# A change to a kernel

A Trainium2 kernel in raw Bass. Each change is traced through the code before it is run; then its result is given, and at the end why.

## The inputs

From the reference program:

~~~python
kernel_name = 'mk_conv_preact_d2_conv_nchw64_r2_238195'
~~~

The reference program's inputs, by name, type and shape:

~~~text
x: float32 [4, 32, 128, 128]
L0_conv_W_in: float32 [255, 32]
L0_conv_W_dw: float32 [85, 1, 3, 3]
L0_conv_fft_weight: float32 [85, 1, 1, 8, 5]
L0_conv_W_out: float32 [32, 85]
L1_conv_W_in: float32 [255, 32]
L1_conv_W_dw: float32 [85, 1, 3, 3]
L1_conv_fft_weight: float32 [85, 1, 1, 8, 5]
L1_conv_W_out: float32 [32, 85]
~~~

## The kernel

This version passes the check below. Parts that the changes do not touch are left out, as marked.

~~~python
from contextlib import ExitStack
import numpy as np
import concourse.bass as bass
import concourse.mybir as mybir
F32 = mybir.dt.float32
F16 = mybir.dt.float16
I32 = mybir.dt.int32
ALU = mybir.AluOpType
ACT = mybir.ActivationFunctionType
AX = mybir.AxisListType
LAYERS = 2
B, C, H, W = 4, 32, 128, 128
HID = 85
P = 8
Q = 4
BW = W // Q
TH, TW = 16, 8
PIX = TH * TW
STRIPS = BW // TW
TPS = H // TH
TPI = STRIPS * TPS
LT = B * TPI
TILES = LAYERS * LT
ALL = LAYERS * B * STRIPS
SC = (H + 2) * TW
SW = H * TW
IW = H * BW
GC = Q * HID
XS = 16.0
WS = 32.0
BS = 256.0
US = 1 / 128
SS = XS * WS
EPS = 1e-5
HI, LO = 0, 1
LEAD = 2
DRAIN = 3
# ... lines 38 to 43 stand in the diff
KH = P * (P // 2 + 1)
A, BB, T = range(3)
KINDS = 3
GROUPS = [((HI, 0, HI), (HI, 1, HI)),
          ((HI, 0, LO), (HI, 1, LO)),
          ((LO, 0, HI), (LO, 1, HI)),
          ((HI, -1, HI), (HI, -1, LO))]
PASSES = [(A, -1), (A, 0), (A, 1), (BB, -1), (BB, 0), (BB, 1), (T, -1)]
NPASS = len(PASSES)
# ... lines 53 to 60 left out
PIECES = ((0, 72), (72, H))
# ... lines 62 to 72 left out
def build(nc, x_in, edges_in, w_raw, w_fft, w_out, waves, squares, fold, sums, y_out):
    ctx = ExitStack()
    with ctx:
        def sb(name, shape, dt=F32):
            return ctx.enter_context(nc.sbuf_tensor(name, shape, dt))
        def sem(name):
            return ctx.enter_context(nc.semaphore(name))
        x = sb("x", [128, B, H, BW])
        edge1 = sb("edge1", [128, B, 2, H])
        out_edge = sb("out_edge", [128, H])
        xn = sb("xn", [128, H, TW + 2])
        parts = [sb(f"parts{i}", [128, 2, 3, SC], F16) for i in range(2)]
        stack = [sb(f"stack{i}", [128, KINDS, Q, SC], F16) for i in range(2)]
        yo = [sb(f"yo{i}", [128, SW]) for i in range(2)]
        edge = [yo[0][:, :].rearrange("p (b s h) -> p b s h", b=B, s=2), edge1]
        waves_sb = sb("waves", [128, 2, 128], F16)
        bas, inv = waves_sb[:, 0, :], waves_sb[:, 1, :]
        id16 = sb("id16", [128, 128], F16)
# ... lines 91 to 101 stand in the diff
        vl = sb("vl", [128, 9, HID], F16)
        wh = sb("wh", [128, 3 * HID], F16)
        wl = sb("wl", [128, 3 * HID], F16)
        amax = sb("amax", [128, LAYERS, 3])
        top = sb("top", [3, LAYERS])
        spread = sb("spread", [3, LAYERS, 3])
        tops = sb("tops", [128, LAYERS, 2])
        p2 = sb("p2", [128, LAYERS, 2])
        ip2 = sb("ip2", [128, LAYERS, 2])
# ... lines 111 to 117 stand in the diff
        gathered = sb("gathered", [128, Q, 2 * STRIPS * 6])
        apart = gathered
        inside = sb("inside", [128, 2])
        mv = sb("mv", [128, len(STATS), 2])
        ve = sb("ve", [128, 1])
        power = sb("power", [128, 1])
        nr = sb("nr", [128, 3])
        rstd = sb("rstd", [128, len(STATS)])
        rstd_edge = sb("rstd_edge", [128, len(STATS), 2])
        table = sb("table", [128, 1])
        xt = sb("xt", [128, PAIR, 2, 128], F16)
        xf = sb("xf", [128, 2, 2, GROUP * 128], F16)
        xs = sb("xs", [3 * C, HELD, Q, GROUP * 128], F16)
        g = sb("g", [128, 2, GC])
        y32 = sb("y32", [128, 2, GC])
        yh = sb("yh", [128, 2, GC], F16)
# ... lines 134 to 144 stand in the diff
        s_id = sem("s_id")
        s_waves = sem("s_waves")
# ... lines 147 to 152 stand in the diff
        s_x1 = sem("s_x1")
        s_rows = {strip: sem(f"s_rows{strip}") for strip in ROWS_BESIDE}
        s_edge_in = [sem(f"s_edge_in{i}") for i in range(2)]
        s_zero = sem("s_zero")
        s_amax = sem("s_amax")
        s_turned = sem("s_turned")
        s_spread = sem("s_spread")
        s_top = sem("s_top")
        s_fold = sem("s_fold")
# ... lines 162 to 189 left out
        s_stk = [[sem(f"s_stk_{kind}{i}") for kind in ("pairs", "thirds")] for i in range(2)]
        s_act_thirds = [sem(f"s_act_thirds{i}") for i in range(2)]
        s_first = [[[sem(f"s_first_{by}_{kind}_{i}") for kind in ("pairs", "thirds")] for by in ("sp", "pool", "act")]
                   for i in range(len(PIECES))]
        s_id16 = sem("s_id16")
        s_xt_made = sem("s_xt_made")
        s_xt = sem("s_xt")
        s_dft = sem("s_dft")
        s_xfh = sem("s_xfh")
# ... lines 199 to 204 stand in the diff
        s_yl = sem("s_yl")
        s_gate = sem("s_gate")
# ... lines 207 to 213 stand in the diff
        s_out = [sem(f"s_out{i}") for i in range(2)]
        block = ctx.enter_context(nc.Block())
        def need(eng, semaphore, value):
            if value > 0:
                eng.wait_ge(semaphore, value)
        def steps():
            return range(-LEAD, TILES + DRAIN)
        def live(i, offset):
            return 0 <= i + offset < TILES
        def layer(tile):
            return tile // LT
# ... lines 225 to 234 left out
        def load_pair(eng, strip, load, loaded, a=0, z=SC):
            k, q = load
            (part, dx, _), (part2, dx2, _) = GROUPS[k]
            src = parts[strip % 2][C * q:C * q + C, part, dx + 1:dx2 + 2, a:z]
            if dx2 == dx:
                src = src.broadcast_to([C, 2, z - a])
            eng.dma_start(stack[strip % 2][C * k:C * k + C, A:BB + 1, q, a:z], src).then_inc(loaded, 16)
        def load_third(eng, strip, load, loaded, a=0, z=SC):
            k, q = load
            z = min(z, SC - TW * k)
            eng.dma_start(stack[strip % 2][C * k:C * k + C, T, q, a:z],
                          parts[strip % 2][C * q:C * q + C, LO, 0, a + TW * k:z + TW * k]).then_inc(loaded, 16)
        def load_strip(eng, strip):
            need(eng, s_s, (strip - 1) * TPS)
# ... lines 249 to 270 left out
        def load_rows(sp, strip, n):
            if n in ROWS_BESIDE.get(strip, {}):
                b, part = ROWS_BESIDE[strip][n]
                rows = H // (2 * STRIPS)
                sp.dma_start(x[:, b, rows * part:rows * part + rows, :].rearrange("p r w -> p (r w)"),
                             x_in[:, b * IW + rows * BW * part:b * IW + rows * BW * (part + 1)]).then_inc(s_rows[strip], 16)
        def send(sp, e):
            l, b = STATS[e]
            sp.wait_ge(s_st, e + 1 - JOINED)
            sp.dma_start(sums[e], st[l][:, :, :].rearrange("p a b -> p (a b)")).then_inc(s_sent, 16)
        def gather(sp, e):
            sp.wait_ge(s_sent, 16 * (e + 1 - JOINED))
            sp.wait_ge(s_mv, e)
            for q in range(Q):
                sp.dma_start(gathered[C * q:C * q + C, :, :],
# ... lines 286 to 288 left out
        def load_piece(eng, piece, by):
            (hi, lo, thirds), loaded = FIRST_LOADS[piece][by], s_first[piece][by]
            first, last = PIECES[piece]
            a, z = (TW * (1 + first) if first else 0), (TW * (1 + last) if last < H else SC)
# ... lines 293 to 306 left out
            for load in thirds:
                load_third(eng, 0, load, loaded[1], a - 2 * TW if a else 0, z - 2 * TW if z < SC else SC)
# ... lines 309 to 314 left out
        def loads_at(h, q):
            return {2: (3, 4, 4, 5), 3: (6, 7, 7, 8)}[h][q] if h < 4 else GROUP * h - 7 + q
        turning = {turns_at(p): p for p in range(2, PAIRS)}
        transforming = {transforms_at(p): p for p in range(2, PAIRS)}
        leaving = {leaves_at(h): h for h in range(1, GROUPS_OF_TILES)}
        leaving_high = {leaves_at(h) - (1 if h >= 4 else 0): h for h in range(1, GROUPS_OF_TILES)}
# ... lines 321 to 333 left out
        def load_row(eng, h, q, k, loaded):
            need(eng, s_z, GROUP * (h - HELD + 1))
            eng.wait_ge((s_xfh, s_xfl)[SPECTRA[k]], h + 1)
            eng.dma_start(xs[C * k:C * k + C, h % HELD, q, :],
                          xf[C * q:C * q + C, h % 2, SPECTRA[k], :]).then_inc(loaded, 16)
        def load_spectrum(eng, h, q, loaded):
            for k in range(3):
                load_row(eng, h, q, k, loaded)
        def store(sp, strip):
            at = (strip - B * STRIPS) * SW
            sp.wait_ge(s_res, (strip + 1) * TPS // OUT)
            sp.dma_start(y_out[:, at:at + SW], yo[strip % 2][:, :]).then_inc(s_out[strip % 2], 16)
        @block.sync
        def _(sp):
            for k in range(STRIPS):
                rows = H // STRIPS
                sp.dma_start(x[:, 0, rows * k:rows * k + rows, :].rearrange("p r w -> p (r w)"),
                             x_in[:, rows * BW * k:rows * BW * (k + 1)]).then_inc(s_x0[k], 16)
            sp.dma_start(raw[0][:, :], w_raw[0]).then_inc(s_w[0], 16)
# ... lines 353 to 359 stand in the diff
            for piece in range(len(PIECES)):
                load_piece(sp, piece, 0)
            for q in (0, 1):
                load_spectrum(sp, 1, q, s_xs_first[1][0])
            for strip in range(1, ALL):
                load_strip(sp, strip)
                if strip == 1:
                    sp.dma_start(edge[0][:, 1:B, :, :], edges_in[:, 1:B, :, :]).then_inc(s_edge_in[1], 16)
                if strip >= B * STRIPS + 2:
                    store(sp, strip - 2)
            for strip in (ALL - 2, ALL - 1):
                store(sp, strip)
            for parity in s_out:
                sp.wait_ge(parity, 16 * B * STRIPS // 2)
        @block.tensor
        def _(pe):
            mm = nc.tensor.matmul
            pe.wait_ge(s_id, 16)
            def weights(l, turned, folded):
                pe.wait_ge(s_amax, l + 1)
                nc.tensor.transpose(turned, amax[:, l, :], id32).then_inc(s_turned, 1)
                if l == 0:
                    pe.wait_ge(s_fold_in, 16)
                mm(folded, fold_sb[:, :], fft[l][:, :], start=True, stop=True).then_inc(s_fold, 1)
            def spread_out(l, everywhere):
                pe.wait_ge(s_spread, l + 1)
                mm(everywhere, ones[:, :], spread[:, l, :], start=True, stop=True).then_inc(s_top, 1)
            def join(e):
                pe.wait_ge(s_apart, e + 1)
                mm(ps_o[:, 0:Q * 2 * STRIPS * 6], same, apart[:, :, :].rearrange("p q n -> p (q n)"),
                   start=True, stop=True).then_inc(s_joined, 1)
            join(0)
# ... lines 392 to 402 stand in the diff
                need(pe, s_xt, p if p != 1 else 0)
                bank = ps_s[1] if p == 1 else ps_xt
                for j in range(PAIR):
                    at = TW + PIX * ((PAIR * p + j) % TPS)
                    for part in (HI, LO):
                        col = 128 * (2 * j + part)
                        m = mm(bank[:, col:col + 128], parts[strip % 2][:, part, 1, at:at + PIX], id16[:, :],
                               start=True, stop=True)
                m.then_inc(s_xt_made, 1)
            def transform(p):
                pe.wait_ge(s_xt, p + 1)
                if p % 2 == 0:
                    need(pe, s_xfl, p // 2)
                turned_pixels = xts[1] if p == 1 else xt
                for j in range(PAIR):
                    out = ps_x[:, 128 * ((PAIR * p + j) % GROUP):128 * ((PAIR * p + j) % GROUP) + 128]
                    mm(out, turned_pixels[:, j, HI, :], bas, start=True, stop=False)
                    m = mm(out, turned_pixels[:, j, LO, :], bas, start=False, stop=True)
# ... lines 421 to 427 left out
            def pixels(kind, i, q, dy, rows=128):
                at = TW * (1 + TH * (i % TPS) + dy)
                return stack[(i // TPS) % 2][0:rows, kind, q, at:at + PIX]
            def conv(i, q):
                w = cw[layer(i)]
                for m, (kind, dy) in enumerate(PASSES):
                    rows = 3 * C if kind == T else 128
                    mm(ps_s[i % 2][:, HID * q:HID * (q + 1)], pixels(kind, i, q, dy, rows), w[0:rows, m, :],
                       start=(q == 0 and m == 0), stop=False)
            def gate(i, bands):
                for q in bands:
                    t = mm(ps_g[:, HID * q:HID * (q + 1)], pixels(A, i, q, 0), pw[layer(i)][:, 1, :],
                           start=(q == 0), stop=(q == Q - 1))
                return t
            def spectra_loaded(h):
                if h == 0:
                    for by in range(2):
                        pe.wait_ge(s_xs_first[0][by], 16 * len(FIRST_SPECTRA[by]))
                elif h == 1:
# ... lines 447 to 453 stand in the diff
                    for by, loads in enumerate(FIRST_LOADS[tile // (TPS // 2)]):
                        need(pe, s_first[tile // (TPS // 2)][by][kind], count(loads, kind))
                elif kind == 0:
                    strip_stacked(pe, strip)
            def begins(tile):
                return tile % TPS == 0 or tile == TPS // 2
            def conv_begins(i):
                if begins(i):
                    stacks_loaded(i, 0)
                    stacks_loaded(i, 1)
                if i % LT == 0:
                    pe.wait_ge(s_projection, PROJECTIONS * (layer(i) + 1))
                    pe.wait_ge(s_taps, TAPS * (layer(i) + 1))
            for i in steps():
                if i > 0 and live(i, 0):
# ... lines 469 to 482 stand in the diff
                if i == 8:
                    spread_out(1, everywhere[1])
                if i == 13:
                    pe.wait_ge(s_res, 2)
                    join(1)
                if live(i, -6) and i % OUT == 2:
                    tile = i - 6
                    k = tile % (2 * OUT)
                    if tile == OUT:
                        pe.wait_ge(s_weff, LAYERS)
                    if tile == 2 * OUT:
# ... lines 494 to 502 stand in the diff
                    gate(i, range(Q // 2))
                    if i > 0:
                        conv(i, 1)
                if i in turning and i >= 0:
                    turn(turning[i])
                if live(i, 0):
                    gate(i, range(Q // 2, Q)).then_inc(s_gate, 1)
                    conv(i, 2)
                    conv(i, 3)
                if live(i, 2):
                    if (i + 2) % LT == 0:
                        pe.wait_ge(s_projection, PROJECTIONS * (layer(i + 2) + 1))
                        pe.wait_ge(s_weff, layer(i + 2) + 1)
                    if (i + 2) % GROUP == 0:
                        spectra_loaded((i + 2) // GROUP)
                    need(pe, s_y, i + 2)
                    col = 128 * ((i + 2) % GROUP)
                    for q in range(Q):
                        z = mm(ps_z[:, HID * q:HID * (q + 1)], xs[:, (i + 2) // GROUP % HELD, q, col:col + 128],
                               pw[layer(i + 2)][0:3 * C, 0, :], start=(q == 0), stop=(q == Q - 1))
# ... lines 523 to 531 left out
                if live(i, 0):
                    s, k = ps_s[i % 2], i % 2
                    need(pe, s_yh, i + 1)
                    mm(s[:, 0:GC], inv, yh[:, k, :], start=False, stop=False)
                    need(pe, s_yl, i + 1)
                    mm(s[:, 0:GC], inv, yl[:, k, :], start=False, stop=True).then_inc(s_s, 1)
        @block.scalar
        def _(act):
# ... lines 540 to 542 left out
            def hi_of_projection(l):
                act.wait_ge(s_scaled, l + 1)
                need(act, s_projection, PROJECTIONS * l)
                need(act, s_wl, l)
                nc.scalar.activation(wh[:, :], win[l], ACT.Copy).then_inc(s_wh, 1)
            def hi_of_taps(l):
                act.wait_ge(s_merged, l + 1)
                need(act, s_taps, TAPS * l)
                need(act, s_vl, l)
                nc.scalar.activation(vh[:, :, :].rearrange("p t o -> p (t o)"), wdw[l], ACT.Copy).then_inc(s_vh, 1)
            def rows(group):
                return slice(C * group, C * group + C)
            def projection(l, k):
# ... lines 556 to 558 left out
                nc.scalar.activation(pw[l][rows(k), :, :], w[rows(k), HID:3 * HID].rearrange("p (a o) -> p a o", a=2),
                                     ACT.Copy).then_inc(s_projection, 1)
            def taps(l, kind, k):
# ... lines 562 to 564 left out
                nc.scalar.activation(cw[l][rows(k), 3 * kind:3 * kind + 3, :], (vh, vl)[part][rows(k), dx + 1::3, :],
                                     ACT.Copy).then_inc(s_taps, 1)
            def third(l, k):
                act.wait_ge(s_vh, l + 1)
                nc.scalar.activation(cw[l][rows(k), 6, :], vh[rows(k), 3 * k, :], ACT.Copy).then_inc(s_taps, 1)
# ... lines 570 to 576 left out
            def hi(strip, dx, rows):
                nc.scalar.activation(
                    parts[strip % 2][:, HI, 1 + dx, TW:TW + SW].rearrange("p (r w) -> p r w", w=TW)[:, rows],
                    xn[:, rows, 1 + dx:1 + dx + TW], ACT.Copy).then_inc(s_xh, 1)
            def hi_part(strip, dx):
# ... lines 582 to 585 left out
                hi(strip, dx, slice(0, H))
            act.wait_ge(s_table, 1)
            nc.scalar.activation(table[:, :], table[:, :], ACT.Gelu)
            act.wait_ge(s_zero, 4 + LAYERS)
            def turned_over(p):
                act.wait_ge(s_xt_made, p + 1)
                need(act, s_dft, p if p != 1 else 0)
                nc.scalar.activation((xts[1] if p == 1 else xt[:, :, :, :]).rearrange("p a b n -> p (a b n)"),
                                     (ps_s[1] if p == 1 else ps_xt)[:, :], ACT.Copy).then_inc(s_xt, 1)
            def hi_of_spectrum(h):
                act.wait_ge(s_dft, 2 * h + 2)
                if h in (2, 3):
# ... lines 598 to 604 stand in the diff
            hi(0, ORDER[1], slice(*PIECES[0]))
            turned_over(0)
            turned_over(1)
            hi_of_projection(0)
            hi_of_spectrum(0)
            hi(0, ORDER[2], slice(*PIECES[0]))
            act.wait_ge(s_xn, 4)
            hi(0, ORDER[0], slice(*PIECES[1]))
            hi_of_taps(0)
            for n in range(PROJECTIONS):
                placing(0, n)
            for n in (6, 11, 12, 13, 10):
                placing(0, n)
            load_piece(act, 0, 2)
            hi(0, ORDER[1], slice(*PIECES[1]))
            hi(0, ORDER[2], slice(*PIECES[1]))
# ... lines 621 to 634 stand in the diff
                    turned_over(turning[i])
                if live(i, 2):
                    need(act, s_y, i + 3)
                    need(act, s_s, i + 1)
                    nc.scalar.activation(yh[:, i % 2, :], y32[:, i % 2, :], ACT.Copy).then_inc(s_yh, 1)
                if i == -1:
                    turned_over(turning[i])
                if i < 0:
                    for dx in (ORDER[0:1], ORDER[1:])[i + LEAD]:
                        hi_part(1, dx)
                strip, mine = staged(i, {1: 1, 3: 3, 5: 5}, {2: 1, 3: 3, 5: 5})
# ... lines 646 to 651 stand in the diff
                    need(act, s_s, (strip - 1) * TPS)
                    for load in THIRDS_BY_ACT[i % TPS]:
                        load_third(act, strip, load, s_act_thirds[strip % 2])
                if i == 37:
                    hi_of_projection(1)
                if i == 46:
                    hi_of_taps(1)
                if 70 <= i <= 119 and i % TPS in (TPS - 2, TPS - 1):
                    placing(1, 2 * ((i + 2) // TPS - 9) + (i % TPS == TPS - 1))
        @block.gpsimd
        def _(pool):
# ... lines 663 to 668 left out
            def edge_out(b, side):
                strip = STRIPS * b + (STRIPS - 1) * side
                pool.wait_ge(s_res, (strip + 1) * TPS // OUT)
                need(pool, s_edge, 16 * (2 * b + side))
                nc.gpsimd.tensor_copy(out_edge[:, :], x[:, b, :, (BW - 1) * side]).then_inc(s_out_edge, 1)
            def edge_across(b, side):
                pool.wait_ge(s_out_edge, 2 * b + side + 1)
                if side:
                    dst, src = edge[1][C:128, b, 0, :], out_edge[0:128 - C, :]
                else:
                    pool.wait_ge(s_cleared, 1)
                    dst, src = edge[1][0:128 - C, b, 1, :], out_edge[C:128, :]
                pool.dma_start(dst, src).then_inc(s_edge, 16)
            root(0)
            for piece in range(len(PIECES)):
                load_piece(pool, piece, 1)
            for i in steps():
                if i == 0:
# ... lines 687 to 693 stand in the diff
                    k = i % 2
                    need(pool, s_s, i + 1)
                    need(pool, s_yh, i + 3)
                    nc.gpsimd.tensor_tensor(yl[:, k, :], y32[:, k, :], yh[:, k, :], ALU.subtract).then_inc(s_yl, 1)
                for e, at in AGGREGATING.items():
                    if i == at:
                        root(e)
                strip = (i - 4) // TPS - 1
                if 0 <= strip < B * STRIPS and strip % STRIPS in (0, STRIPS - 1):
# ... lines 703 to 707 left out
        @block.vector
        def _(dve):
            links = [0]
            v = nc.vector
            def link(ins):
                links[0] += 1
                ins.then_inc(s_chain, 1)
                dve.wait_ge(s_chain, links[0])
            def maxima(l):
                dve.wait_ge(s_w[l], 32)
                for k, (rows, w) in enumerate(((128, win[l]), (128, wdw[l]), (KH, fft[l][:, :]))):
                    last = v.tensor_reduce(amax[0:rows, l, k:k + 1], w, AX.X, ALU.max, apply_absolute_value=True)
                last.then_inc(s_amax, 1)
            def turned_maxima(l):
                dve.wait_ge(s_turned, l + 1)
                dve.wait_ge(s_fold, l + 1)
                link(v.tensor_reduce(top[:, l:l + 1], turned[l], AX.X, ALU.max))
                dve.wait_ge(s_id, 16)
                v.tensor_scalar(spread[:, l, :], squares_sb[0:3, 0, 0:3], top[:, l:l + 1], None, ALU.mult).then_inc(s_spread, 1)
            def scales(l):
                dve.wait_ge(s_top, l + 1)
                every = everywhere[l]
                v.tensor_scalar(tops[:, l, 0:1], every[:, 0:1], 1e-30, None, ALU.max)
                link(v.tensor_reduce(tops[:, l, 1:2], every[:, 1:3], AX.X, ALU.max))
                link(v.tensor_scalar(tops[:, l, 1:2], tops[:, l, 1:2], 1e-30, None, ALU.max))
                link(v.tensor_scalar(p2[:, l, :].bitcast(I32), tops[:, l, :].bitcast(I32), 0x7F800000, None,
# ... lines 734 to 740 stand in the diff
                taps = wdw[l].rearrange("p (t o) -> p t o", t=9)
                dve.wait_ge(s_scaled, l + 1)
                v.scalar_tensor_tensor(taps, taps, ip2[:, l, 1:2],
                                       win[l][:, None, 0:HID].broadcast_to([128, 9, HID]),
                                       ALU.mult, ALU.mult).then_inc(s_merged, 1)
            def lo_of_projection(l):
                dve.wait_ge(s_wh, l + 1)
                need(dve, s_projection, PROJECTIONS * l)
                v.tensor_tensor(wl[:, :], win[l], wh[:, :], ALU.subtract).then_inc(s_wl, 1)
            def lo_of_taps(l):
                dve.wait_ge(s_vh, l + 1)
                need(dve, s_taps, TAPS * l)
                v.tensor_tensor(vl[:, :, :], wdw[l].rearrange("p (t o) -> p t o", t=9), vh[:, :, :],
                                ALU.subtract).then_inc(s_vl, 1)
            def spectrum(l):
                dve.wait_ge(s_fold, l + 1)
                v.tensor_scalar(weff[l][:, :], folded[l], ip2[:, l, 1:2], 1.0 / (BS * BS * US),
                                ALU.mult, ALU.mult).then_inc(s_weff, 1)
            def first_taps():
                dve.wait_ge(s_vl, 1)
                for part, groups in ((vh, slice(0, 3 * C)), (vl, slice(C, 2 * C))):
                    last = v.tensor_copy(cw[0][groups, 0:6, :].rearrange("p (k t) o -> p k t o", k=2),
                                         part[groups, :, :].rearrange("p (t d) o -> p d t o", d=3)[:, 1:3, :, :])
                    if part is vh:
                        link(last)
                last.then_inc(s_taps, 6)
            def image_stats(b, n):
                rows = H // (2 * STRIPS)
                if b == 0:
                    dve.wait_ge(s_x0[n // 2], 16)
                elif b == 1:
                    need(dve, s_x1, 16 if n == 0 else 0)
# ... lines 773 to 781 left out
                last = v.bn_stats(st[0][:, n, :], x[:, b, rows * n:rows * n + rows, :].rearrange("p r w -> p (r w)"))
                if n == 2 * STRIPS - 1:
                    if b < JOINED:
                        link(last)
                    else:
                        last.then_inc(s_st, 1)
            def part_bands(b):
                need(dve, s_joined, b)
                v.tensor_tensor(apart[:, :, :],
                                st[0][:, :, :].rearrange("p a b -> p (a b)")[:, None, :].broadcast_to([128, Q, 2 * STRIPS * 6]),
                                own[:, :, None].broadcast_to([128, Q, 2 * STRIPS * 6]), ALU.mult).then_inc(s_apart, 1)
            def half_stats(strip, h):
# ... lines 794 to 797 left out
                last = v.bn_stats(st[1][:, 2 * k + h, :], x[:, b, row:row + H // 2, TW * k:TW * k + TW])
                if h == 1 and k == STRIPS - 1:
                    last.then_inc(s_st, 1)
            def aggregate(e):
                if e < JOINED:
                    dve.wait_ge(s_joined, e + 1)
                    v.bn_aggr(mv[:, e, :], ps_o[:, 0:Q * 2 * STRIPS * 6]).then_inc(s_mv, 1)
# ... lines 805 to 807 left out
            def variance(e):
                dve.wait_ge(s_mv, e + 1)
                v.tensor_scalar(ve[:, :], mv[:, e, 1:2], EPS, None, ALU.add).then_inc(s_var, 1)
            def refine(e):
                dve.wait_ge(s_root, e + 1)
                v.tensor_scalar(nr[:, 1:2], nr[:, 0:1], nr[:, 0:1], ve[:, 0:1], ALU.mult, ALU.mult).then_inc(s_nr1, 1)
            def refine_more(e):
                dve.wait_ge(s_nr1, e + 1)
                v.tensor_scalar(nr[:, 2:3], nr[:, 1:2], -0.5, 1.5, ALU.mult, ALU.add).then_inc(s_nr2, 1)
            def inverse_root(e):
                dve.wait_ge(s_nr2, e + 1)
                v.tensor_scalar(rstd[:, e:e + 1], nr[:, 2:3], nr[:, 0:1], XS, ALU.mult, ALU.mult).then_inc(s_rstd, 1)
            def edge_root(e):
                dve.wait_ge(s_rstd, e + 1)
                v.tensor_scalar(rstd_edge[:, e, :], inside[:, :], rstd[:, e:e + 1], None, ALU.mult).then_inc(s_norm, 1)
            NORMALIZING = [(aggregate, variance), (refine, refine_more), (inverse_root, edge_root)]
            def normalize(strip, rows):
                l, b, k = place(strip)
                e = STATS.index((l, b))
                left, right = (1 if k == 0 else 0), TW + (1 if k == STRIPS - 1 else 2)
                v.tensor_scalar(xn[:, rows, left:right], x[:, b, rows, TW * k + left - 1:TW * k + right - 1],
                                mv[:, e, 0:1], rstd[:, e:e + 1], ALU.subtract, ALU.mult).then_inc(s_xn, 1)
                if k in (0, STRIPS - 1):
# ... lines 831 to 835 left out
                    v.tensor_scalar(xn[:, rows, (TW + 1) * side], edge[l][:, b, side, rows],
                                    mv[:, e, 0:1], rstd_edge[:, e, side:side + 1],
                                    ALU.subtract, ALU.mult).then_inc(s_xn, 1)
            def norm(strip):
# ... lines 840 to 842 left out
                normalize(strip, slice(0, H))
            def norm_piece(piece):
                dve.wait_ge(s_norm, 1)
                normalize(0, slice(*PIECES[piece]))
            def lo(strip, dx, rows):
                part = parts[strip % 2][:, :, 1 + dx, TW:TW + SW].rearrange("p a (r w) -> p a r w", w=TW)
                v.tensor_tensor(part[:, LO, rows], xn[:, rows, 1 + dx:1 + dx + TW], part[:, HI, rows],
                                ALU.subtract).then_inc(s_xl, 1)
            def lo_part(strip, dx):
                dve.wait_ge(s_xn, norms(strip))
                dve.wait_ge(s_xh, splits(strip, ORDER.index(dx)))
                lo(strip, dx, slice(0, H))
            def lo_piece(piece, *shifts):
                dve.wait_ge(s_xn, 2 * piece + 2)
                for dx in shifts:
                    dve.wait_ge(s_xh, len(ORDER) * piece + ORDER.index(dx) + 1)
                    lo(0, dx, slice(*PIECES[piece]))
            def lo_of_spectrum(h):
                dve.wait_ge(s_xfh, h + 1)
                v.scalar_tensor_tensor(xf[:, h % 2, 1, :], ps_x[:, :], US, xf[:, h % 2, 0, :],
# ... lines 863 to 868 stand in the diff
                v.memset(parts[i][:, :, :, SC - TW:SC], 0.0).then_inc(s_zero, 1)
            for l in range(LAYERS):
                v.memset(pw[l][:, :, :], 0.0).then_inc(s_zero, 1)
            link(v.memset(inside[:, :], 1.0))
            v.memset(inside[0:C, 0:1], 0.0)
            v.memset(inside[128 - C:128, 1:2], 0.0)
            link(v.memset(own[:, :], 0.0))
            for q in range(Q):
                last = v.memset(own[C * q:C * q + C, q:q + 1], 1.0)
            link(last)
            dve.wait_ge(s_id, 16)
            v.tensor_copy(id16[:, :], id32).then_inc(s_id16, 1)
# ... lines 881 to 899 left out
            lo_of_spectrum(0)
            lo_piece(0, ORDER[2])
            lo_piece(1, ORDER[0])
            spectrum(0)
            lo_of_taps(0)
            first_taps()
            for i in steps():
                if live(i, -1):
# ... lines 908 to 914 stand in the diff
                    strip, mine = staged(i, {0: 0, 2: 2, 4: 4, 6: 6}, {1: 0, 3: 2, 4: 4, 6: 6})
                    for part in mine:
                        if part == 0:
                            if strip != STRIPS:
                                norm(strip)
                        else:
                            lo_part(strip, ORDER[part // 2 - 1])
                if i == 0:
                    lo_part(1, ORDER[2])
                if i >= 0:
                    split_beside()
                if i == (STRIPS - 2) * TPS:
                    norm(STRIPS)
                if live(i, 2):
                    k = i % 2
                    need(dve, s_z, i + 3)
                    need(dve, s_yl, i + 1)
                    v.tensor_tensor(y32[:, k, :].rearrange("p (q o) -> p q o", q=Q),
# ... lines 933 to 938 stand in the diff
                    row = TH * (tile % TPS)
                    need(dve, s_o, tile // OUT + 1)
                    if l == LAYERS - 1 and tile % TPS == 0:
# ... lines 942 to 950 stand in the diff
                if i == -2:
                    lo_piece(1, *ORDER[1:])
                    norm(1)
                if i == -1:
                    lo_part(1, ORDER[0])
                    lo_part(1, ORDER[1])
                if i == 2:
                    maxima(1)
# ... lines 959 to 975 left out
def fourier():
    yy, xx = np.meshgrid(np.arange(P), np.arange(P), indexing="ij")
    values, heights, sources, seen = [], [], [], set()
    for kh in range(P):
        for kw in range(P // 2 + 1):
# ... lines 981 to 984 left out
            theta = 2 * np.pi * (kh * yy + kw * xx) / P
            src = [(kh, kw), mirror] if kw in (0, P // 2) else [(kh, kw)]
            if mirror == (kh, kw):
                values.append(np.cos(theta))
                heights.append(1 / P)
                sources.append(src[:1])
            else:
                for wave in (np.cos(theta), np.sin(theta)):
                    values.append(wave)
                    heights.append(np.sqrt(2) / P)
                    sources.append(src)
    assert len(values) == P * P
    return [v.reshape(-1) for v in values], heights, sources
def constants():
    values, heights, sources = fourier()
    full = np.zeros((2, PIX, PIX))
    fold = np.zeros((KH, 128))
    for n, (wave, height, src) in enumerate(zip(values, heights, sources)):
        size = np.abs(wave)
        if ((size > 0.1) & (size < 0.9)).any():
            scales = ((1393 / 32, 985 / 32), (1970 / 32, 1393 / 32))
        else:
            scales = ((float(np.float16(BS * height)), 0.0),) * 2
        for way, (one, root) in enumerate(scales):
            held = np.sign(wave) * np.where(size > 0.9, one, np.where(size > 0.1, root, 0.0))
            for half in range(2):
                for p in range(P * P):
                    full[way, (half * P + p // P) * TW + p % P, half * P * P + n] = held[p]
        for kh, kw in src:
            fold[kh * (P // 2 + 1) + kw, [n, P * P + n]] += (BS * height) ** 2 / (scales[0][0] * scales[1][0]) / len(src)
    assert (full == full.astype(np.float16)).all()
    return {"waves": np.stack([full[0], full[1].T], 1).astype(np.float16),
            "squares": np.stack([np.eye(128), np.tile(np.eye(C), (Q, Q))], 1).astype(np.float32),
            "fold": fold.astype(np.float32)}
def kernel(**inputs):
    import concourse.bacc as bacc
    from concourse.bass_utils import run_bass_kernel_spmd
    x = np.asarray(inputs["x"]).reshape(B, C, H, Q, BW).transpose(3, 1, 0, 2, 4)
    edges = np.zeros((Q, C, B, 2, H), x.dtype)
    edges[1:, :, :, 0] = x[:-1, ..., -1]
    edges[:-1, :, :, 1] = x[1:, ..., 0]
    arrays = {"x": np.ascontiguousarray(x).reshape(Q * C, B * IW), "edges": edges.reshape(Q * C, B, 2, H)}
    for l in range(LAYERS):
        raw = {k: np.asarray(inputs[f"L{l}_conv_{k}"]) for k in ("W_in", "W_dw", "fft_weight", "W_out")}
        w_in = np.tile(raw["W_in"].T, (Q, 1))
# ... lines 1030 to 1036 stand in the diff
          for k, a in arrays.items()}
    y = nc.dram_tensor("out_y", (Q * C, B * IW), F32, kind="ExternalOutput").ap()
    sums = [nc.dram_tensor(f"sums{e}", (128, 2 * STRIPS * 6), F32, kind="Internal").ap() for e in range(len(STATS))]
    per_layer = [[ap[f"{k}{l}"] for l in range(LAYERS)] for k in ("w_raw", "w_fft", "w_out")]
    build(nc, ap["x"], ap["edges"], *per_layer, ap["waves"], ap["squares"], ap["fold"], sums, y)
    got = run_bass_kernel_spmd(nc, [{"in_" + k: a for k, a in arrays.items()}], core_ids=[0])
    y = got.results[0]["out_y"].reshape(Q, C, B, STRIPS, H, TW)
    return np.ascontiguousarray(y.transpose(2, 1, 4, 0, 3, 5)).reshape(B, C, H, W)
~~~

## The check

Each version is built for the chip and then run in the instruction-level simulator with its race detector on. The run must end, and the outputs must be finite and agree with the reference within bounds. A version can fail by a data race, a semaphore race, a deadlock, NaN or inf, wrong values, a read of memory that it has not written, or a refusal by the build. The simulator fills memory that was never written with NaN and refuses most reads of bytes that still belong to an earlier tile.

## Change 1, to the kernel above

~~~diff
--- before.py
+++ after.py
@@ -38,6 +38,8 @@
 WARM = (2, 20)
 OUT = 4
 PAIR, GROUP = 2, 4
+BLOCK = 32
+BLOCKS = -(-HID // BLOCK)
 HELD = 3
 PAIRS, GROUPS_OF_TILES = TILES // PAIR, TILES // GROUP
 SPECTRA = (0, 0, 1)
@@ -91,11 +93,11 @@
         squares_sb = sb("squares_sb", [128, 2, 128])
         id32, same = squares_sb[:, 0, :], squares_sb[:, 1, :]
         own = sb("own", [128, Q])
-        turned_results = sb("turned_results", [128, 2 * OUT * Q * 128])
+        turned_results = sb("turned_results", [128, 2 * OUT * Q * BLOCKS * BLOCK])
         raw = [turned_results[:, 0:12 * HID], yo[1][:, 0:12 * HID]]
-        last = turned_results[0:KH, (2 * OUT - 1) * Q * 128:]
+        last = turned_results[0:KH, (2 * OUT - 1) * Q * BLOCKS * BLOCK:]
         fold_sb, fft = last[:, 0:128], [last[:, 128 + HID * i:128 + HID * (i + 1)] for i in range(LAYERS)]
-        ones = turned_results[0:3, (2 * OUT - 1) * Q * 128 + 384:2 * OUT * Q * 128]
+        ones = sb("ones", [3, 128])
         win = [r[:, 0:3 * HID] for r in raw]
         wdw = [r[:, 3 * HID:] for r in raw]
         vh = sb("vh", [128, 9, HID], F16)
@@ -111,7 +113,7 @@
         cw = [sb(f"cw{i}", [128, NPASS, HID], F16) for i in range(LAYERS)]
         pw = [sb(f"pw{i}", [128, 2, HID], F16) for i in range(LAYERS)]
         weff = [sb(f"weff{i}", [128, HID]) for i in range(LAYERS)]
-        wo = [sb(f"wo{i}", [HID, C]) for i in range(LAYERS)]
+        wo = [sb(f"wo{i}", [128, BLOCKS, C]) for i in range(LAYERS)]
         gsc = [sb(f"gsc{i}", [128, 1]) for i in range(LAYERS)]
         osc = [sb(f"osc{i}", [128, 1]) for i in range(LAYERS)]
         st = [sb(f"st{i}", [128, 2 * STRIPS, 6]) for i in range(LAYERS)]
@@ -134,11 +136,14 @@
         yl = sb("yl", [128, 2, GC], F16)
         xts = [xt, yh[:, :, :].rearrange("p k o -> p (k o)")[:, 0:PAIR * 2 * 128].rearrange(
             "p (a b n) -> p a b n", a=PAIR, b=2)]
-        ft = turned_results[0:HID, :].rearrange("p (t q n) -> p t q n", q=Q, n=128)
+        f = sb("f", [128, 2, Q, BLOCKS * BLOCK])
+        ft = turned_results[:, :].rearrange("p (t q b n) -> p t q b n", q=Q, b=BLOCKS, n=BLOCK)
         def bank(name):
             return ctx.enter_context(nc.psum_tensor(name, [128, 512], F32))
         ps_s = [bank("ps_s0"), bank("ps_s1")]
-        ps_xt, ps_x, ps_g, ps_z, ps_ft, ps_o = (bank(n) for n in ("ps_xt", "ps_x", "ps_g", "ps_z", "ps_ft", "ps_o"))
+        ps_xt, ps_x, ps_g, ps_z = (bank(n) for n in ("ps_xt", "ps_x", "ps_g", "ps_z"))
+        ps_os = [bank("ps_o0"), bank("ps_o1")]
+        ps_o = ps_os[0]
         turned = [ps_g[0:3, 0:128], ps_o[0:3, 0:128]]
         folded = [ps_z[:, 8:8 + HID], ps_o[:, 128:128 + HID]]
         everywhere = [ps_z[:, 0:3], ps_o[:, 256:259]]
@@ -147,6 +152,7 @@
         s_fold_in = sem("s_fold_in")
         s_w = [sem(f"s_w{i}") for i in range(LAYERS)]
         s_wo = sem("s_wo")
+        s_wo_scaled = sem("s_wo_scaled")
         s_x0 = [sem(f"s_x0_{i}") for i in range(STRIPS)]
         s_apart = sem("s_apart")
         s_joined = sem("s_joined")
@@ -199,6 +205,7 @@
         s_xfl = sem("s_xfl")
         s_xs_first = [[sem(f"s_xs_first_{by}_{h}") for by in ("sp", "pool")] for h in range(2)]
         s_xs = [sem(f"s_xs{i}") for i in range(HELD)]
+        s_xs_act = [sem(f"s_xs_act{i}") for i in range(HELD)]
         s_z = sem("s_z")
         s_y = sem("s_y")
         s_yh = sem("s_yh")
@@ -207,7 +214,6 @@
         s_gelu = sem("s_gelu")
         s_s = sem("s_s")
         s_f = sem("s_f")
-        s_ftp = sem("s_ftp")
         s_ft = sem("s_ft")
         s_o = sem("s_o")
         s_res = sem("s_res")
@@ -353,7 +359,7 @@
             sp.dma_start(edge[0][:, 0, :, :], edges_in[:, 0, :, :]).then_inc(s_edge_in[0], 16)
             sp.dma_start(waves_sb[:, :, :], waves).then_inc(s_waves, 16)
             for l in range(LAYERS):
-                sp.dma_start(wo[l][:, :], w_out[l]).then_inc(s_wo, 16)
+                sp.dma_start(wo[l][:, :, :], w_out[l]).then_inc(s_wo, 16)
             sp.dma_start(raw[1][:, :], w_raw[1]).then_inc(s_w[1], 16)
             sp.dma_start(fft[1][:, :], w_fft[1]).then_inc(s_w[1], 16)
             sp.dma_start(x[:, 1, :, :].rearrange("p r w -> p (r w)"), x_in[:, IW:2 * IW]).then_inc(s_x1, 16)
@@ -392,11 +398,10 @@
             weights(0, turned[0], folded[0])
             spread_out(0, everywhere[0])
             pe.wait_ge(s_waves, 16)
-            pe.wait_ge(s_wo, 16 * LAYERS)
             pe.wait_ge(s_id16, 1)
             def warm(n):
                 for _ in range(n):
-                    mm(ps_ft[:, 0:256], bas, waves_sb[:, :, :].rearrange("p a n -> p (a n)"), start=True, stop=True)
+                    mm(ps_os[1][:, 0:256], bas, waves_sb[:, :, :].rearrange("p a n -> p (a n)"), start=True, stop=True)
             def turn(p):
                 strip = PAIR * p // TPS
                 pe.wait_ge(s_xl, (1 if p < 2 else 1 + len(ORDER)) if strip == 0 else splits(strip, 0))
@@ -447,7 +452,8 @@
                     for by in range(2):
                         pe.wait_ge(s_xs_first[1][by], 16 * 2 * 3)
                 else:
-                    pe.wait_ge(s_xs[h % HELD], 16 * 3 * Q * ((h - 2) // HELD + 1))
+                    pe.wait_ge(s_xs[h % HELD], 16 * 3 * (Q - 1) * ((h - 2) // HELD + 1))
+                    pe.wait_ge(s_xs_act[h % HELD], 16 * 3 * ((h - 2) // HELD + 1))
             def stacks_loaded(tile, kind):
                 strip = tile // TPS
                 if strip == 0:
@@ -469,14 +475,6 @@
                     need(pe, s_f, i - 1)
                     conv_begins(i)
                     conv(i, 0)
-                if live(i, -2):
-                    k = i % 2
-                    need(pe, s_f, i - 1)
-                    need(pe, s_ft, i - 2)
-                    for q in range(Q):
-                        t = nc.tensor.transpose(ps_ft[0:HID, q * 128:(q + 1) * 128],
-                                                g[:, k, HID * q:HID * (q + 1)], id32)
-                    t.then_inc(s_ftp, 1)
                 if i == 7:
                     pe.wait_ge(s_res, 1)
                     weights(1, turned[1], folded[1])
@@ -494,9 +492,17 @@
                         pe.wait_ge(s_mv, JOINED)
                     need(pe, s_ft, tile + OUT)
                     need(pe, s_res, tile // OUT)
-                    for q in range(Q):
-                        o = mm(ps_o[C * q:C * q + C, :], wo[layer(tile)][:, :], ft[:, k:k + OUT, q, :],
-                               start=True, stop=True)
+                    if tile % LT == 0:
+                        pe.wait_ge(s_wo_scaled, layer(tile) + 1)
+                    for n in range(2):
+                        for block in range(BLOCKS):
+                            for half in range(2):
+                                rows = slice(BLOCK * (2 * half + n), BLOCK * (2 * half + n + 1))
+                                out = ps_os[half][:, 0:OUT * 2 * BLOCK].rearrange("p (t n x) -> p t n x", n=2, x=BLOCK)
+                                for q in range(Q):
+                                    o = mm(out[C * q:C * q + C, :, n, :], wo[layer(tile)][rows, block, :],
+                                           ft[rows, k:k + OUT, q, block, :],
+                                           start=(block == 0), stop=(block == BLOCKS - 1))
                     o.then_inc(s_o, 1)
                 if live(i, 0):
                     need(pe, s_gelu, i)
@@ -598,7 +604,8 @@
                     for by in range(2):
                         act.wait_ge(s_xs_first[h - 2][by], 16 * (len(FIRST_SPECTRA[by]) if h == 2 else 2 * 3))
                 elif h > 3:
-                    act.wait_ge(s_xs[(h - 2) % HELD], 16 * 3 * Q * ((h - 4) // HELD + 1))
+                    act.wait_ge(s_xs[(h - 2) % HELD], 16 * 3 * (Q - 1) * ((h - 4) // HELD + 1))
+                    act.wait_ge(s_xs_act[(h - 2) % HELD], 16 * 3 * ((h - 4) // HELD + 1))
                 nc.scalar.activation(xf[:, h % 2, 0, :], ps_x[:, :], ACT.Copy, scale=US).then_inc(s_xfh, 1)
             act.wait_ge(s_xn, 2)
             hi(0, ORDER[0], slice(*PIECES[0]))
@@ -621,14 +628,9 @@
             for i in steps():
                 if i in leaving_high:
                     hi_of_spectrum(leaving_high[i])
-                if live(i, -2):
-                    need(act, s_ftp, i - 1)
-                    need(act, s_o, (i - 2 - 2 * OUT) // OUT + 1)
-                    nc.scalar.activation(ft[:, (i - 2) % (2 * OUT), :, :].rearrange("p q n -> p (q n)"), ps_ft[0:HID, 0:Q * 128],
-                                         ACT.Copy).then_inc(s_ft, 1)
                 if live(i, 0):
                     need(act, s_gate, i + 1)
-                    need(act, s_ftp, i - 1)
+                    need(act, s_f, i - 1)
                     nc.scalar.activation(g[:, i % 2, :], ps_g[:, 0:GC], ACT.Gelu,
                                          scale=gsc[layer(i)][:, 0:1]).then_inc(s_gelu, 1)
                 if i in turning and i != -1:
@@ -646,6 +648,9 @@
                 if i >= 0:
                     for part in mine:
                         hi_part(strip, ORDER[part // 2])
+                for h in range(2, GROUPS_OF_TILES):
+                    if loads_at(h, Q - 1) == i:
+                        load_spectrum(act, h, Q - 1, s_xs_act[h % HELD])
                 strip = i // TPS + 1
                 if i >= 0 and i % TPS in THIRDS_BY_ACT and strip < ALL:
                     act.wait_ge(s_xl, splits(strip, ORDER.index(-1)))
@@ -687,7 +692,7 @@
                     for q in (2, 3):
                         load_spectrum(pool, 1, q, s_xs_first[1][1])
                 for h in range((i + 4) // GROUP, (i + 7) // GROUP + 1):
-                    for q in range(Q):
+                    for q in range(Q - 1):
                         if 2 <= h < GROUPS_OF_TILES and loads_at(h, q) == i:
                             load_spectrum(pool, h, q, s_xs[h % HELD])
                 if live(i, 2):
@@ -734,7 +739,10 @@
                                      ALU.bitwise_and))
                 link(v.reciprocal(ip2[:, l, :], p2[:, l, :]))
                 v.tensor_scalar(gsc[l][:, :], p2[:, l, 0:1], 1.0 / SS, None, ALU.mult)
-                v.tensor_scalar(osc[l][:, :], p2[:, l, 0:1], p2[:, l, 1:2], 1.0 / SS, ALU.mult, ALU.mult)
+                link(v.tensor_scalar(osc[l][:, :], p2[:, l, 0:1], p2[:, l, 1:2], 1.0 / SS, ALU.mult, ALU.mult))
+                dve.wait_ge(s_wo, 16 * LAYERS)
+                v.tensor_scalar(wo[l][:, :, :].rearrange("p b c -> p (b c)"), wo[l][:, :, :].rearrange("p b c -> p (b c)"),
+                                osc[l][:, 0:1], None, ALU.mult).then_inc(s_wo_scaled, 1)
             def scale(l):
                 v.tensor_scalar(win[l], win[l], ip2[:, l, 0:1], WS, ALU.mult, ALU.mult).then_inc(s_scaled, 1)
             def merge(l):
@@ -863,6 +871,7 @@
                                        ALU.mult, ALU.subtract).then_inc(s_xfl, 1)
             v.memset(table[:, :], 0.0).then_inc(s_table, 1)
             v.memset(ones[:, :], 1.0)
+            v.memset(f[:, :, :, HID:], 0.0)
             link(v.memset(amax[:, :, :], 0.0))
             for i in range(2):
                 v.memset(parts[i][:, :, :, 0:TW], 0.0).then_inc(s_zero, 1)
@@ -908,7 +917,8 @@
                     k = (i - 1) % 2
                     need(dve, s_s, i)
                     need(dve, s_gelu, i)
-                    v.tensor_tensor(g[:, k, :], ps_s[k][:, 0:GC], g[:, k, :], ALU.mult).then_inc(s_f, 1)
+                    v.tensor_tensor(f[:, k, :, 0:HID], ps_s[k][:, 0:GC].rearrange("p (q o) -> p q o", q=Q),
+                                    g[:, k, :].rearrange("p (q o) -> p q o", q=Q), ALU.mult).then_inc(s_f, 1)
                 if i in leaving:
                     lo_of_spectrum(leaving[i])
                 def split_beside():
@@ -933,6 +943,11 @@
                                     ps_z[:, 0:GC].rearrange("p (q o) -> p q o", q=Q),
                                     weff[layer(i + 2)][:, None, :].broadcast_to([128, Q, HID]),
                                     ALU.mult).then_inc(s_y, 1)
+                if live(i, -1):
+                    dve.wait_ge(s_f, i)
+                    need(dve, s_o, (i - 1 - 2 * OUT) // OUT + 1)
+                    v.transpose(ft[:, (i - 1) % (2 * OUT), :, :, :].rearrange("p q b n -> p (q b n)"),
+                                f[:, (i - 1) % 2, :, :].rearrange("p q h -> p (q h)")).then_inc(s_ft, 1)
                 if live(i, -6) and i % OUT == 2:
                     tile = i - 6
                     l, b, k = place(tile // TPS)
@@ -942,9 +957,12 @@
                         need(dve, s_out[k % 2], 16 * ((tile // TPS - B * STRIPS) // 2))
                     xv = x[:, b, row:row + OUT * TH, TW * k:TW * k + TW]
                     staging = yo[k % 2][:, TW * row:TW * (row + OUT * TH)].rearrange("p (r w) -> p r w", w=TW)
-                    v.scalar_tensor_tensor(xv if l + 1 < LAYERS else staging,
-                                           ps_o[:, :].rearrange("p (r w) -> p r w", w=TW),
-                                           osc[l][:, 0:1], xv, ALU.mult, ALU.add).then_inc(s_res, 1)
+                    for half in range(2):
+                        old, new = (r.rearrange("p (t s r) w -> p t s r w", t=OUT, s=2)[:, :, half, :, :]
+                                    for r in (xv, xv if l + 1 < LAYERS else staging))
+                        o = v.tensor_tensor(new, ps_os[half][:, 0:OUT * 2 * BLOCK].rearrange(
+                            "p (t r w) -> p t r w", t=OUT, w=TW), old, ALU.add)
+                    o.then_inc(s_res, 1)
                     if l + 1 < LAYERS:
                         dve.wait_ge(s_res, tile // OUT + 1)
                         half_stats(tile // TPS, tile % TPS // OUT)
@@ -1030,7 +1048,9 @@
         w_dw = np.broadcast_to(raw["W_dw"].reshape(HID, 9).T.reshape(9 * HID), (Q * C, 9 * HID))
         arrays[f"w_raw{l}"] = np.ascontiguousarray(np.concatenate([w_in, w_dw], 1))
         arrays[f"w_fft{l}"] = np.ascontiguousarray(raw["fft_weight"].reshape(HID, -1).T)
-        arrays[f"w_out{l}"] = np.ascontiguousarray(raw["W_out"].T)
+        w_out = np.zeros((BLOCKS * BLOCK, C), np.float32)
+        w_out[0:HID] = raw["W_out"].T
+        arrays[f"w_out{l}"] = np.ascontiguousarray(np.tile(w_out.reshape(BLOCKS, BLOCK, C).transpose(1, 0, 2), (128 // BLOCK, 1, 1)))
     arrays.update(constants())
     nc = bacc.Bacc("TRN2", target_bir_lowering=False, num_devices=1)
     ap = {k: nc.dram_tensor("in_" + k, a.shape, mybir.dt.from_np(a.dtype), kind="ExternalInput").ap()
~~~

### Trace

1. The diff, hunk by hunk.
- New constants `BLOCK = 32`, `BLOCKS = 3`.
- `turned_results` goes from 4096 to 8·4·3·32 = 3072 columns; `last` starts at 2688; `ones` gets its own tensor.
- `wo[l]` becomes [128, 3, 32].
- New `f` [128, 2, 4, 96]; `ft` becomes a 128-partition view (t=8, q=4, b=3, n=32).
- `ps_ft` is replaced by `ps_os[1]`; `ps_o = ps_os[0]`.
- New semaphores `s_wo_scaled`, `s_xs_act`; `s_ftp` removed.
- The `wo` DMA takes the 3-D shape.
- PE drops the `s_wo` wait; `warm` writes `ps_os[1]`.
- PE and ACT waits on `s_xs` are split into `s_xs` and `s_xs_act`.
- The PE transposes into `ps_ft` are removed.
- The output matmul becomes 24·2 matmuls on 32-row tiles into `ps_os[half]`.
- The ACT copy into `ft` is removed; Gelu waits `s_f`.
- ACT loads spectrum band q=3; POOL loads q=0..2.
- DVE scales `wo` by `osc`, zeroes `f[..., HID:]`, writes the product into `f`, transposes `f` into `ft`, and adds the residual in two halves.
- The host pads and tiles `w_out`.

2. Space and aliases. PSUM: 2 + 4 + 2 = 8 banks, as before. SBUF per partition: `turned_results` −4096 B, `f` +3072, `ones` +512, `wo` +2·256; net 0. `raw[0]` needs 1020 columns of 3072. `last` has 384 columns and `fft[1]` ends at 128+170 = 298. It fits.

3. `ft` over `raw[0]`. A slot is 384 columns, so `raw[0]` covers slots 0 to 2. The first transpose is at i=1 on DVE. DVE's readers of `raw[0]` (`lo_of_taps(0)` and earlier) precede the loop, with linked instructions between. ACT's readers `hi_of_projection(0)` and `hi_of_taps(0)` increment `s_wh` and `s_vh`, which DVE waits on in `lo_of_projection` and `lo_of_taps`. The order holds.

4. `ft` slot 7 over `fold_sb` and `fft`. Tile 7 is transposed at DVE i=8. PE reads `fold_sb` and `fft[1]` in `weights(1, ...)` at i=7, after `conv(7, 0)`. DVE at i=8 has `need(dve, s_s, i)` = 8. That increment sits on the last matmul of PE step 7, issued after the fold matmul. The Trainium skill, "PSUM — Partial Sum Buffer", states that matmuls start and complete in program order, so the fold is finished. `maxima(1)` read `fft[1]` at DVE i=2, with many same-engine waits since. No overlap remains.

5. `g` and `f`. Gelu i writes `g[:, i%2]`, last read by the product of tile i−2, which raises `s_f` to i−1: `need(act, s_f, i - 1)` matches. The product at DVE step i writes `f[:, (i-1)%2]`; `dve.wait_ge(s_f, i)` precedes the transpose that reads it. Is the slot rewritten before its transpose ends? Slot k is read by the transpose at step i−2 (tile i−3) and rewritten at step i. At step i−1 DVE waits `s_f >= i-1`, raised by the product issued after that transpose on the same in-order queue. The pad columns 85:96 are zeroed before `link(v.memset(amax...))`, which waits for completion. Reads of `f` see written bytes.

6. `ft` counts. One `s_ft` per tile. PE at tile t needs `s_ft >= t+4`, reached at DVE step t+4; PE is at i = t+6. Overwrite: tile j=8 needs `s_o >= 1`, j=12 needs 2, j<8 gives a value ≤ 0. `s_o` 1 comes at PE step 6, which needs `s_ft` 4 from DVE step 4. No cycle forms.

7. `wo` scaling. `scales(l)` waits `s_wo >= 32`, links `osc`, scales in place and raises `s_wo_scaled`. PE waits l+1 at tile 0 (i=6) and tile 128. The `wo` DMAs on SP precede `load_piece` and wait on nothing. The call sites of `scales` are left out. The dropped PE wait on `s_wo` is covered by the new one.

8. Spectrum loads. ACT adds 3·16 = 48 per h to `s_xs_act[h % 3]`; POOL adds 144 to `s_xs`. h=2: 144 and 48; h=5: 288 and 96. These match both waits. Can ACT block in `load_row`? h=2 at i=5 needs `s_xfh`, `s_xfl` ≥ 3 and `s_z` ≥ 0; h=4 at i=12 needs `s_z >= 8`, given by PE step 5, and `s_xfl >= 5`. `leaves_at` is left out; POOL formerly loaded q=0 of h=4 at i=9, three steps earlier, so the spectrum is expected before i=12. A wait can be met early only if group h+3 is in flight; its loads need `s_z >= 4(h+1)`, which PE raises after consuming h. For ACT's wait on h−2, its own load of h+1 comes later in its stream; POOL's load of h+1 waits `s_xfh >= h+2`, raised only after this wait. Unambiguous.

9. Layout. The DVE transpose works on 32×32 blocks: `ft[32r+j, t, q, b, x] = f[32r+x, q, 32b+j]`. Row group r holds pixels 32r..32r+31. With r = 2·half+n, bank `half` column (t, n, x) is pixel 64·half+32n+x, rows 8·half..8·half+7 at w=8, which matches `(t s r) w` with s=half. `wo[32r+j, b, c]` = W_out.T[32b+j, c], zero above 85. The values agree.

10. Accumulation flags. For n=0, `start=True` at block 0 clears bank `half` × quadrant q; blocks 1 and 2 add. n=1 starts after n=0 has finished; it clears bits, not data, and writes other columns. Sums survive.

11. Row tiles and banks. For n=0 rows 0:32 write `ps_os[0]` and rows 64:96 write `ps_os[1]`: different banks. For n=1 rows 32:64 write `ps_os[0]` and rows 96:128 write `ps_os[1]`. So each bank × quadrant is written by two row tiles. Issue order at the boundary: n=0, block 2: (rows 0, bank 0, q0..3), (rows 64, bank 1, q0..3); n=1, block 0: (rows 32, bank 0, q0..3), (rows 96, bank 1, q0..3). No semaphore stands between them; only the last matmul increments `s_o`. The Trainium skill, "TensorE: Matmul & The Clock Gate", states that matmuls on distinct row groups run concurrently, starting about 4 ns apart; in-order start and end does not stop overlap. The matmul (rows 32, bank 0, q0) uses tile (32, 0), free of the eight before it, and can run while (rows 0, bank 0, q0) still writes. The PSUM page states that different row tiles may not access one bank at once, that software must synchronize them, and that such writes into one bank × quadrant raise a collision. Nothing printed orders them; this first happens at i=6, tile 0.

12. Remaining legality. The residual `tensor_tensor` has one PSUM input and three free dimensions (t, r, w). Operand starts 0/32/64/96 are legal tile positions, and `wo` and `ft` share their rows. `need(pe, s_res, tile // OUT)` guards both banks against the DVE reads, as `s_res` sits on the second add. The waits around `warm` calls are left out.

13. Weighing. Space, counts, layout and semaphores close. The open fault is step 11: unsynchronized writes from two row tiles into the same bank × quadrant at the n boundary, present in every output group. A build refusal of the strided output or transpose is less supported. The forecast is a PSUM bank conflict.

Verdict before the run: it fails with a data race (chance of passing: 40 in 100).

### Result

The version failed with a data race.

~~~text
PsumBankConflict: PSUM bank conflict (core 0): PE WRITE(ps_o0) and the earlier PE WRITE(ps_o0) both use PSUM bank 6, partitions 0-31, and nothing orders them: the earlier instruction is PE instruction #362 and engine PE is only synchronized with PE instructions through #292. PSUM collision: two Tensor Engine matmuls from different row tiles (stationary operands at SBUF partitions 0 and 32, tiling mode 32x32) write the same PSUM bank quadrant (partitions 0-31 and 0-31) without ordering. The PE array runs different row tiles of one tiling mode concurrently; on trn2 this is NRT error 1004 (PSUM_COLLISION) at 4 or more fp32 columns per matmul and silently wrong sums at 1-2 columns.
Prior Instruction I-1598 :  PE Matmult out=[dt.float32@ps_o0_set:[[512, 32], [64, 4], [1, 32]]] in=[dt.float32@turned_results_set+64:[[3072, 32], [384, 4], [1, 32]], dt.float32@wo0_set+64:[[96, 32], [1, 32]]] start_tensor_calc=False stop_tensor_calc=True tile_size=(32, 32) tile_position=(0, 0) 
Current Instruction I-1606 :  PE Matmult out=[dt.float32@ps_o0_set+32:[[512, 32], [64, 4], [1, 32]]] in=[dt.float32@turned_results_set+98304:[[3072, 32], [384, 4], [1, 32]], dt.float32@wo0_set+3072:[[96, 32], [1, 32]]] start_tensor_calc=True stop_tensor_calc=False tile_size=(32, 32) tile_position=(32, 0) 
~~~

## Trying a fix

Step 11 found this fault: instruction I-1598 is rows 0, block 2, n=0 and I-1606 is rows 32, block 0, n=1, both on `ps_o0` partitions 0-31. A repair can make the PE wait for n=0 to complete; bank `ps_o1` needs the same for rows 64 and 96.

~~~diff
--- before.py
+++ after.py
@@ -216,4 +216,5 @@
         s_f = sem("s_f")
         s_ft = sem("s_ft")
+        s_row_tiles = sem("s_row_tiles")
         s_o = sem("s_o")
         s_res = sem("s_res")
@@ -504,4 +505,7 @@
                                            ft[rows, k:k + OUT, q, block, :],
                                            start=(block == 0), stop=(block == BLOCKS - 1))
+                        if n == 0:
+                            o.then_inc(s_row_tiles, 1)
+                            pe.wait_ge(s_row_tiles, tile // OUT + 1)
                     o.then_inc(s_o, 1)
                 if live(i, 0):
~~~

The last n=0 matmul raises `s_row_tiles` once per output group, and matmuls complete in order, so the wait covers both banks before n=1 starts. The count is `tile // OUT + 1`, and the increment precedes its wait on the same queue, so no deadlock follows. The next group is already held by `s_res`. The remaining risk is a fault hidden after tile 0, in the transpose, the two residual adds or the left-out lines; passing is likelier than not. Chance of passing: 82 in 100.

The patched version passed the check.

The run confirms that one wait per output group closes the reported conflict and that no second fault shows under the check; the patched version was not run on a chip. It cures the fault. What it gives up is the overlap of n=0 with n=1, including a little that was safe: rows 32 on `ps_o0` also wait for the last rows 64 matmuls on `ps_o1`. The rest of the change stays.

## Why change 1 failed

The rule is in the Trainium skill, "PSUM — Partial Sum Buffer": different row tiles must not use one bank at once, and software must synchronize them. The collision that it reports between two such writes is per bank × quadrant, so disjoint columns do not help. Before the change each band took one matmul over all `HID` rows of `wo`, so no second row tile wrote the bank, and `s_res` kept the groups apart.

Each matmul writes 4·32 = 128 fp32 columns, so by that page an overlap on a chip raises error 1004 (not run).

The trace in hindsight. The forecast before the first run was right, and step 11 decided it.

Step 10 is false in "n=1 starts after n=0 has finished": program order fixes the order of starts and completions but lets row tiles overlap. Step 11 contradicts it and is the one that holds. Step 10's "Sums survive" rested on that sentence, so it did not follow for change 1; in the patched version the wait makes the sentence true.

Steps 7, 8 and 12 rested on left-out lines (`scales` calls, `leaves_at`, `warm`). The patched version keeps those lines and passed, and the strided output and DVE transpose built.

To carry over. When a change splits a matmul into row tiles, list for each PSUM bank × quadrant the start partitions of the stationary operands that write it. Wherever that start changes between matmuls of one tiling mode, look for an explicit PE drain or a PE wait that is met only after the earlier matmul completes, whether its semaphore is raised by that matmul, by one issued after it (as `s_row_tiles` is), or by another engine that waited for either (as `s_res` is), since program order alone does not keep row tiles from overlapping.
